# A change to a kernel

A Trainium2 kernel in raw Bass. Each change is traced through the code before it is run; then its result is given, and at the end why.

## The inputs

The reference program's inputs, by name, type and shape:

~~~text
x: float32 [32, 32, 512]
ctx_1024: float32 [32, 257, 512]
mask_Bx1xS2_if1: int32 [32, 1, 257]
L0_xattn_Wq: float32 [512, 512]
L0_xattn_bq: float32 [512]
L0_xattn_Wk: float32 [512, 512]
L0_xattn_bk: float32 [512]
L0_xattn_Wv: float32 [512, 512]
L0_xattn_bv: float32 [512]
L0_xattn_Wo: float32 [512, 512]
L0_xattn_bo: float32 [512]
L0_attn_qkv_weights: float32 [512, 1536]
L0_ffn_q_w: float32 [512, 512]
L0_ffn_q_b: float32 [512]
L0_ffn_k_w: float32 [512, 256]
L0_ffn_k_b: float32 [256]
L0_ffn_v_w: float32 [512, 256]
L0_ffn_v_b: float32 [256]
L0_ffn_o_w: float32 [512, 512]
L0_ffn_o_b: float32 [512]
L0_ffn_router_w: float32 [512, 8]
L0_ffn_router_b: float32 [8]
L0_ffn_w1: float32 [8, 512, 1024]
L0_ffn_b1: float32 [8, 1024]
L0_ffn_w2: float32 [8, 1024, 512]
L0_ffn_b2: float32 [8, 512]
L1_attn_Wq: float32 [2, 128, 512]
L1_attn_Wk: float32 [128, 512]
L1_attn_Wv: float32 [128, 512]
L1_attn_Wo: float32 [512, 256]
L1_ffn_router_w: float32 [8, 512]
L1_ffn_w1: float32 [8, 512, 2048]
L1_ffn_w2: float32 [8, 2048, 512]
~~~

## The kernel

This version passes the check below. Parts that the changes do not touch are left out, as marked.

~~~python
from contextlib import ExitStack
import numpy as np
import concourse.bass as bass
from concourse import mybir
F32 = mybir.dt.float32
F32R = mybir.dt.float32r
I32 = mybir.dt.int32
U32 = mybir.dt.uint32
ALU = mybir.AluOpType
ACT = mybir.ActivationFunctionType
X = mybir.AxisListType.X
ds = bass.ds
P = 128
B, S, D = 32, 32, 512
SK = 257
SKP = SK + 1
K = D // P
T = B * S // P
NB = P // S
# ... lines 20 to 23 left out
E = 8
ST = 2 * B * S // P + E - 1
F0, F1 = 1024, 2048
HS = 128
EPS = 1e-5
NEG = -1e9
BIG = 3e38
TABLES = {}
_at = 0
# ... lines 33 to 39 stand in the diff
def tables():
    p = np.arange(P)
    t = {}
    t["ident"] = np.eye(P)
    t["ones"] = np.ones((P, P))
    t["before"] = p[:, None] < p[None, :]
    t["eye_tile"] = (np.arange(32)[None, None] == NB * np.arange(T)[None, :, None] + (p // S)[:, None, None])
    t["causal"] = np.where(np.tril(np.ones((S, S)))[p % S] > 0, BIG, NEG)
    theta = np.float32(10000.0) ** (np.float32(-2.0) * np.arange(0, HS, 2, dtype=np.float32) / np.float32(HS))
    angle = (p % S).astype(np.float32)[:, None] * theta[None]
    t["cos"] = np.repeat(np.cos(angle), 2, axis=1)
    t["sin"] = np.stack([-np.sin(angle), np.sin(angle)], -1)
    t["block_causal"] = np.where((p[:, None] // S == p[None] // S) & (p[None] <= p[:, None]), 0.0, -1e30)
    t["expert_id"] = np.broadcast_to(np.arange(E), (P, E))
    t["step128"] = np.broadcast_to(np.where(np.arange(E) == 0, -1, P * np.arange(E)), (P, E))
    t["upto"] = np.broadcast_to(np.tril(np.ones((E, E))).reshape(1, -1), (P, E * E))
# ... lines 56 to 62 stand in the diff
    def give_back():
        nc.clear_and_free_semaphores(taken)
        nc.all_engine_barrier()
    ctx.callback(give_back)
    def sem(name):
        taken.append(nc.alloc_semaphore(prefix + name))
        return taken[-1]
    return sem
def passes(pe, out, xs, ws, first, last):
    (x_high, x_low), (w_high, w_low) = xs, ws
    pe.matmul(out, x_high, w_low, start=first, stop=False)
    pe.matmul(out, x_low, w_high, start=False, stop=False)
    return pe.matmul(out, x_high, w_high, start=False, stop=last)
def staggered(steps, groups, it):
    for k in range(len(steps) + len(groups) - 1):
        for behind, group in enumerate(groups):
            if 0 <= k - behind < len(steps) and steps[k - behind]:
                steps[k - behind](it, group)
class Core:
    def __init__(self, nc, ctx, A):
        self.nc, self.A = nc, A
        self.sb = lambda name, shape, dt=F32: ctx.enter_context(nc.sbuf_tensor(name, shape, dt))
        self.x = self.sb("x", [P, T, D])
        self.rows = self.sb("rows", [P, T, D])
        self.probs = self.sb("probs", [P, T, E])
        self.table = self.sb("table", [P, TABLE])
        self.row_of = self.sb("row_of", [P, ST], U32)
        self.gate_of = self.sb("gate_of", [P, ST])
        self.gate = self.sb("gate", [P, T, 2])
        self.expert_of = self.sb("expert_of", [1, ST], I32)
        self.tiles_before = self.sb("tiles_before", [1, E], I32)
        dram = lambda name, rows: nc.dram_tensor(name, [rows, D], F32, kind="Internal").ap()
        self.rows_out = dram("rows_out", (T + 1) * P)
        self.sums = [dram(f"sums{n}", (T + 1) * P) for n in range(2)]
        self.v_last = nc.dram_tensor("v_last", [B, D], F32, kind="Internal").ap()
    def tab(self, name):
        a, n = TABLES[name]
        return self.table[:, a:a + n]
def phase_cross0(nc, core):
    A = core.A
    x, tab = core.x, core.tab
    KM = SK - 1
    BATCHES = T * NB
    with ExitStack() as ctx:
        sb = lambda name, shape, dt=F32: ctx.enter_context(nc.sbuf_tensor("c0_" + name, shape, dt))
        sem = semaphores(nc, ctx, "c0_")
        pb = lambda name, banks: ctx.enter_context(nc.psum_tensor("c0_" + name, [P, banks, 512], F32))
        wq, wo = sb("wq", [P, K, D]), sb("wo", [P, K, D])
        wk, wv = core.rows[:, 0:K, :], core.rows[:, K:2 * K, :]
# ... lines 112 to 117 left out
        lastT = sb("lastT", [P, K, B])
        klast = sb("klast", [P, B, G])
# ... lines 120 to 125 left out
        qT = sb("qT", [P, G, NB, S])
        kT = sb("kT", [P, 2, 2, G, SK])
        v = sb("v", [P, 2, 2, D])
        vlast = sb("vlast", [B, D])
        vspread = sb("vspread", [P, B, P])
        sm = sb("sm", [P, 2, G, SK])
        nmax, rsum, rinv = (sb(n, [P, 2, G]) for n in ("nmax", "rsum", "rinv"))
        olast = sb("olast", [P, G, S])
# ... lines 134 to 175 left out
        def _(sp):
# ... lines 177 to 202 left out
            for g in range(G):
                sp.dma_start(vspread[S * g:S * g + S], core.v_last[:, P * g:P * g + P].unsqueeze(0)
                             .to_broadcast([S, B, P])).then_inc(vspread_in, 16)
# ... lines 206 to 209 left out
            for spare in (core.rows_out, *core.sums):
                sp.dma_start(spare[T * P:(T + 1) * P, :], zero[:]).then_inc(rows_cleared, 16)
# ... lines 212 to 224 left out
        def _(pool):
# ... lines 226 to 232 left out
            def low_ctx(i, r, slot, e):
                pool.wait_ge(ctx_high, i + 1)
                pool.tensor_tensor(ctxl[:, slot, :, e, :], raw[:, r], ctxh[:, slot, :, e, :].bitcast(F32),
                                   ALU.subtract).then_inc(ctx_split, 1)
# ... lines 237 to 239 left out
            def tile(j, last=False):
                for b in range(NB):
                    i = NB * j + b
                    if b % 2 == 0 and not (last and b == 2):
                        if not (isinstance(j, int) and j == 0 and b == 0):
# ... lines 245 to 261 left out
        def _(dve):
# ... lines 263 to 269 left out
            def normed(j):
                dve.drain()
                dve.wait_ge(rstd_ready, j + 1)
                dve.tensor_scalar(xn[:], x[:, ds(j, 1), :].rearrange("p a d -> p (a d)"), mv[:, 0:1],
                                  rstd[:, 0:1], ALU.subtract, ALU.mult).then_inc(xn_ready, 1)
            def copy_q(j, u):
                dve.drain()
                dve.wait_ge(t_ready, u)
                dve.tensor_tensor(qT[:].rearrange("p g b q -> p g (b q)"), TB[:, 1, :].rearrange("p (g n) -> p g n", g=G),
                                  bq[:].unsqueeze(2).to_broadcast([P, G, P]), ALU.add).then_inc(t_free[1], 1)
# ... lines 280 to 285 left out
            dve.tensor_tensor(wkl[:], wk, wkh[:].bitcast(F32), ALU.subtract).then_inc(w_split, 1)
# ... lines 287 to 291 left out
            dve.tensor_tensor(wvl[:], wv, wvh[:].bitcast(F32), ALU.subtract).then_inc(w_split, 1)
# ... lines 293 to 299 left out
            dve.tensor_tensor(vlast[:], O[0:B, 0, :], bv[0:B, :], ALU.add).then_inc(vlast_ready, 1)
            dve.wait_ge(klast_done, 1)
            dve.tensor_tensor(klast[:].rearrange("p b g -> p g b"), SC[:, 0, 0:G * B].rearrange("p (g b) -> p g b", g=G),
                              bk[:].unsqueeze(2).to_broadcast([P, G, B]), ALU.add).then_inc(klast_ready, 1)
# ... lines 304 to 312 left out
            def tile(j, first=False, last=False):
                dve.drain()
                dve.wait_ge(mask_in, 16 * j + 16)
                dve.tensor_scalar(bound[:], maskt[:], 0, BIG, ALU.not_equal, ALU.mult).then_inc(bound_made, 1)
                dve.drain()
                dve.tensor_scalar(bound[:], bound[:], NEG, None, ALU.add).then_inc(keep_made, 1)
                for b in range(NB):
# ... lines 320 to 354 left out
                    for g in range(G):
                        rows = slice(S * g, S * g + S)
# ... lines 357 to 365 left out
        def _(act):
# ... lines 367 to 370 left out
            def copy_t(out, u, bank):
                act.wait_ge(t_ready, u)
                act.activation(out, TB[:, bank, 0:out.free_size()], ACT.Copy).then_inc(t_free[bank], 1)
            def high_ctx(r, loads, slot, e):
                act.wait_ge(ctx_in[r], 16 * loads)
                act.activation(ctxh[:, slot, :, e, :], raw[:, r], ACT.Copy).then_inc(ctx_high, 1)
            act.wait_ge(wk_in, 16)
            act.activation(wkh[:], wk, ACT.Copy).then_inc(w_high, 1)
# ... lines 379 to 381 left out
            act.activation(wvh[:], wv, ACT.Copy).then_inc(w_high, 1)
# ... lines 383 to 415 left out
        def _(pe):
# ... lines 417 to 440 left out
            def scores(i, b, hf):
                pe.wait_ge(masked, 2 * i + hf + 1)
                pe.sem_inc(scores_begun, 1)
                for g in range(G):
                    for r in range(2 * hf, 2 * hf + 2):
                        rows = slice(S * r, S * r + S)
# ... lines 447 to 491 left out
            def tile(j, first=False, last=False):
                for b in range(NB):
                    i, s = NB * j + b, b % 2
                    slot = (b // 2 + 1) % 2
                    keys, values = not (last and b >= 2), not (last and b == NB - 1)
# ... lines 497 to 536 left out
                    for r in range(G):
                        for kt in range(2):
                            for g in range(G):
                                rows, cols = slice(S * g, S * g + S), slice(P * g + S * r, P * g + S * r + S)
# ... lines 541 to 552 left out
def router_tensor(pe, core, R, xT, rw, logits, r_ready, r_free, uses, rows_made, logits_made):
    for first in range(0, T, SL):
        for s in range(SL):
            rows_made(pe, first + s)
            pe.wait_ge(r_free[s], uses + first // SL + 1)
# ... lines 558 to 560 left out
        for s in range(SL):
            pe.wait_ge(r_free[s], uses + first // SL + 2)
# ... lines 563 to 565 left out
def router_scalar(act, R, xT, lg, r_ready, r_free, uses, shifted, exp_done):
    for t in range(T):
        s = t % SL
        act.wait_ge(r_ready[s], uses + t // SL + 1)
        act.activation(xT[s][:].rearrange("p k n -> p (k n)"), R[s][:], ACT.Copy).then_inc(r_free[s], 1)
# ... lines 571 to 591 left out
def phase_self0(nc, core):
    A, x, tab = core.A, core.x, core.tab
    with ExitStack() as ctx:
        sb = lambda name, shape, dt=F32: ctx.enter_context(nc.sbuf_tensor("s0_" + name, shape, dt))
        sem = semaphores(nc, ctx, "s0_")
# ... lines 597 to 640 left out
        def _(sp):
# ... lines 642 to 646 left out
            for t in range(T):
                sp.wait_ge(r_free[t % SL], USES * (t // SL) + UO + 2)
                sp.dma_start(core.rows_out[P * t:P * t + P, :], core.rows[:, t, :]).then_inc(rows_stored, 16)
# ... lines 650 to 671 left out
        def _(dve):
            def tile(it, s):
                return x[:, ds(SL * it + s, 1), :].rearrange("p a d -> p (a d)")
            def norm(it, slots, k):
# ... lines 676 to 684 left out
                for s in slots:
# ... lines 686 to 690 left out
                    dve.tensor_scalar(xn[s][:], tile(it, s), mv[s][:, 0:1], rstd[s][:, 0:1],
                                      ALU.subtract, ALU.mult).then_inc(xn_ready[s], 1)
# ... lines 693 to 708 left out
            def softmax0(it, slots):
                for s in slots:
                    at_made(dve, s, it, SCORE0)
                    dve.scalar_tensor_tensor(sm[s][:], AT[:, s, :].rearrange("p (h k) -> p h k", h=H), float(DH) ** -0.5,
                                             tab("causal").unsqueeze(1).to_broadcast([P, H, S]), ALU.mult, ALU.min)\
# ... lines 714 to 717 left out
                for s in slots:
                    dve.drain()
                    dve.tensor_tensor(sm[s][:], sm[s][:], nm[s][:].unsqueeze(2).to_broadcast([P, H, S]), ALU.add)\
                       .then_inc(shifted[s], 1)
                exps(it, slots, 0)
            def add_heads(it, slots):
                for s in slots:
                    dve.drain()
                    at_made(dve, s, it, PV0)
                    dve.tensor_tensor(sm[s][:], AT[:, s, :].rearrange("p (h k) -> p h k", h=H),
                                      ri[s][:].unsqueeze(2).to_broadcast([P, H, DH]), ALU.mult).then_inc(at_free[s], 1)
# ... lines 729 to 750 left out
            def softmax1(it, slots):
# ... lines 752 to 755 left out
                for s in slots:
                    dve.drain()
                    dve.tensor_tensor(sm[s][:], AT[:, s, :].rearrange("p (h k) -> p h k", h=H),
                                      nm[s][:].unsqueeze(2).to_broadcast([P, H, S]), ALU.add).then_inc(at_free[s], 1)
# ... lines 760 to 762 left out
            def latent_out(it, slots):
                for s in slots:
                    dve.drain()
                    at_made(dve, s, it, PV1)
                    dve.tensor_tensor(ao[s][:].rearrange("p (h k) -> p h k", h=H), AT[:, s, 0:LAT].rearrange("p (h k) -> p h k", h=H),
                                      ri[s][:].unsqueeze(2).to_broadcast([P, H, KPH]), ALU.mult).then_inc(at_free[s], 1)
                    dve.drain()
                    dve.sem_inc(ao_ready[s], 1)
            def latent_biased(it, slots):
                for s in slots:
                    ready(dve, s, it, UO)
                    dve.tensor_tensor(core.rows[:, ds(SL * it + s, 1), :].rearrange("p a d -> p (a d)"), R[s][:], latob[:],
# ... lines 775 to 784 left out
        def _(act):
            def copy(s, it, n, out, w):
                ready(act, s, it, n)
                act.activation(out, R[s][:, 0:w], ACT.Copy).then_inc(r_free[s], 1)
            def x_T(n):
                def step(it, slots):
                    for s in slots:
                        copy(s, it, n, xT[s][:].rearrange("p k n -> p (k n)"), D)
                return step
# ... lines 794 to 807 left out
            with act.Fori(0, T // SL) as it:
                staggered([x_T(XT0), k_v, exps(0, 1.0), None, x_T(XT1), None, exps(1, float(KPH) ** -0.5), None, o_T], GROUPS, it)
            router_scalar(act, R, xT, lg, r_ready, r_free, USES * (T // SL), lshift, lexp)
        @block.tensor
        def _(pe):
# ... lines 813 to 816 left out
            def transposes(s, it, n, src, count):
                free(s, it, n)
                for k in range(count):
                    op = pe.transpose(R[s][:, P * k:P * k + P], src[:, P * k:P * k + P], tab("ident"))
# ... lines 821 to 826 left out
            def heads(it, n, s, lhs, rhs, w):
                pe.wait_ge(at_free[s], 4 * it + n + 1)
                pe.sem_inc(heads_begun, 1)
                for h in range(H):
                    for b in range(NB):
                        rows = slice(S * b, S * b + S)
                        op = pe.matmul(AT[rows, s, w * h:w * h + w], lhs(rows, h), rhs(rows, h), start=(h == 0), stop=(h == H - 1),
                                       skip_group_check=True)
                op.then_inc(at_ready[s], 1)
            def x_T(k, n):
                def step(it, slots):
                    for s in slots:
                        pe.wait_ge(xn_ready[s], 2 * it + k + 1)
                        transposes(s, it, n, xn[s], K)
                return step
# ... lines 842 to 878 left out
            with pe.Fori(0, T // SL) as it:
                staggered([x_T(0, XT0), qkv, scores0, sum0, x_T(1, XT1), latent_qkv, scores1, sum1, out], GROUPS, it)
# ... lines 881 to 884 left out
def phase_mixture(nc, core, n, F, biased, eps, scale, prefetch=None, out=None):
    A, tab, probs, x = core.A, core.tab, core.probs, core.x
    TE = T * E
    NF, NC = F // P, F // 512
    HALF = 2
    PIECES = 2 * NC * HALF
    RING = 4
    ROUND = 1.5 * 2 ** 30
    w1d, w2d = A[f"w1_{n}"], A[f"w2_{n}"]
    with ExitStack() as ctx:
        sb = lambda name, shape, dt=F32: ctx.enter_context(nc.sbuf_tensor(f"x{n}_{name}", shape, dt))
        sem = semaphores(nc, ctx, f"x{n}_")
# ... lines 897 to 904 left out
        upto, first = sb("upto", [P, E]), sb("first", [P, E])
        pos, posk = sb("pos", [P, T, E]), sb("posk", [P, 2, T, E])
        slotf, near, minus_lane, tile128, row_part = (sb(a, [P, 2 * T]) for a in (
            "slotf", "near", "minus_lane", "tile128", "row_part"))
        cmp = sb("cmp", [1, ST, E])
        owner = sb("owner", [1, ST])
# ... lines 911 to 915 left out
        w1h, w1l = sb("w1h", [P, K, F], F32R), sb("w1l", [P, K, F], F32R)
        w2h, w2l = sb("w2h", [P, NF, D], F32R), sb("w2l", [P, NF, D], F32R)
        stage = sb("stage", [P, RING, HALF, 512])
        xh, xl = sb("xh", [P, K, P], F32R), sb("xl", [P, K, P], F32R)
        hh, hl = sb("hh", [P, NF, P], F32R), sb("hl", [P, NF, P], F32R)
# ... lines 921 to 938 stand in the diff
        h_copied, hT_made, g_made, hh_made, hl_made = (sem(a) for a in ("h_copied", "hT_made", "g_made", "hh_made", "hl_made"))
        y_part = sem("y_part")
        y_copied, y_added = sem("y_copied"), sem("y_added")
        sums_set, stored = sem("sums_set"), sem("stored")
        x_in = [sem(f"x_in{t}") for t in range(T)]
        block = ctx.enter_context(nc.Block())
        def run_tiles(eng, experts, ahead, middle, end, unrolled=False):
            def stage(work, m, c, e):
                work(m + c // NC, c % NC, e[c // NC])
            def step(m, last=False):
                e = (experts(m), None if last else experts(m + 1))
                for c in range(NC):
                    for work, later in ((ahead, 2), (middle, 1), (end, 0)):
                        if not (last and c + later >= NC):
                            stage(work, m, c + later, e)
# ... lines 954 to 958 left out
            if unrolled:
                for m in range(1, ST - 2):
                    step(m)
            else:
                with eng.Fori(1, ST - 2) as m:
                    step(m)
            step(ST - 2)
            step(ST - 1, last=True)
        def opens_next(m, c):
            return c == NC - 1 and not (isinstance(m, int) and m == ST - 1)
        def wait_count(eng, sem, value):
            if not (isinstance(value, int) and value < 1):
                eng.wait_ge(sem, value)
        def piece(q):
            chunk = q // HALF % NC
            half = q % HALF * (4 // HALF)
            return q < NC * HALF, chunk, half
        @block.sync
        def _(sp):
# ... lines 978 to 980 left out
            def loads(e, first):
                for q in range(PIECES):
                    if not (first and q < RING):
                        sp.wait_ge(split, PIECES * e + q - RING + 1)
                    is_w1, c, k = piece(q)
                    if is_w1:
# ... lines 987 to 989 left out
                    sp.dma_start(stage[:, q % RING], src).then_inc(piece_in[q % RING], 16)
                    if first and q == RING - 1:
# ... lines 992 to 997 left out
            sp.wait_ge(y_added, 16 * ST)
# ... lines 999 to 1005 left out
        def _(dve):
# ... lines 1007 to 1019 left out
            for k in range(2):
                dve.tensor_tensor(pick[:, k], tab("expert_id").unsqueeze(1).to_broadcast([P, T, E]),
                                  idxf[:, :, k:k + 1].to_broadcast([P, T, E]), ALU.is_equal)
# ... lines 1023 to 1025 left out
            for i, back in enumerate((1, 2, 4)):
                dve.drain()
                op = dve.tensor_tensor(scan[i + 1][:, 4:4 + T, :], scan[i][:, 4:4 + T, :], scan[i][:, 4 - back:4 + T - back, :],
                                       ALU.add)
            op.then_inc(scanned, 1)
            dve.tensor_tensor(core.gate[:], top[:, :, 0:2], winv[:].unsqueeze(2).to_broadcast([P, T, 2]), ALU.mult)
# ... lines 1032 to 1044 stand in the diff
            dve.drain()
            dve.tensor_reduce(tiles[:], over[:], X, ALU.add)
            dve.drain()
            dve.scalar_tensor_tensor(over[:], tab("upto").rearrange("p (a b) -> p a b", a=E), float(P),
                                     tiles[:].unsqueeze(1).to_broadcast([P, E, E]), ALU.mult, ALU.mult)
            dve.drain()
            dve.tensor_reduce(upto[:], over[:], X, ALU.add)
            dve.drain()
            dve.scalar_tensor_tensor(first[:], tiles[:], -float(P), upto[:], ALU.mult, ALU.add)
            dve.drain()
            dve.tensor_tensor(pos[:], RP[:, 0, 0:TE].rearrange("p (t e) -> p t e", e=E),
                              first[:].unsqueeze(1).to_broadcast([P, T, E]), ALU.add)
            dve.drain()
            dve.tensor_tensor(posk[:], pos[:].unsqueeze(1).to_broadcast([P, 2, T, E]), pick[:], ALU.mult)
# ... lines 1059 to 1062 left out
            dve.drain()
            dve.scalar_tensor_tensor(minus_lane[:], near[:], ROUND, slotf[:], ALU.subtract, ALU.subtract)
            dve.tensor_scalar(tile128[:], near[:], ROUND, None, ALU.subtract)
            dve.drain()
            dve.scalar_tensor_tensor(tile_hot, tab("tile_id").unsqueeze(1).to_broadcast([P, 2 * T, ST]), float(P),
                                     tile128[:].unsqueeze(2).to_broadcast([P, 2 * T, ST]), ALU.mult, ALU.is_equal)
# ... lines 1069 to 1079 stand in the diff
                   .then_inc(mapped, 1)
            dve.scalar_tensor_tensor(cmp[:], tab("tile_id")[0:1, :].unsqueeze(2).to_broadcast([1, ST, E]), float(P),
                                     upto[0:1, :].unsqueeze(1).to_broadcast([1, ST, E]), ALU.mult, ALU.is_ge)
            dve.tensor_scalar(core.tiles_before[:], first[0:1, :], 1.0 / P, None, ALU.mult)
            dve.drain()
# ... lines 1085 to 1095 stand in the diff
                dve.drain()
                dve.tensor_tensor(mix[:], pick[:, 0], pick[:, 1], ALU.add).then_inc(mixed, 1)
            def splits(e, first):
                if not first:
                    before = dve.value_load(core.tiles_before[0:1, ds(e, 1)], min_val=0, max_val=ST)
                for q in range(PIECES):
                    is_w1, c, k = piece(q)
                    if is_w1:
                        high, low = (w[:, k:k + 2, 512 * c:512 * c + 512] for w in (w1h, w1l))
                    else:
                        high, low = (w[:, 4 * c + k:4 * c + k + 2, :] for w in (w2h, w2l))
# ... lines 1107 to 1116 stand in the diff
                for t in range(T):
                    dve.wait_ge(b2_made, t + 1)
                    dve.wait_ge(x_in[t], 16)
                    dve.tensor_tensor(x[:, t, :], x[:, t, :], RP[:, t % 2, :], ALU.add).then_inc(b2_added, 1)
        @block.gpsimd
        def _(pool):
# ... lines 1123 to 1125 left out
            def gather(m):
                pool.wait_ge(xT_made, m)
                pool.indirect_dma_start(xg, None, core.rows_out,
                                        bass.IndirectOffsetOnAxis(ap=core.row_of[:, m:m + 1], axis=0)).then_inc(rows_in, 16)
            def scatter(m):
                pool.wait_ge(y_copied, m + 2)
                if m == 0:
                    pool.wait_ge(sums_set, 16)
                else:
                    pool.wait_ge(y_added, 16 * m)
# ... lines 1136 to 1142 stand in the diff
                if c == 0 and m >= 2:
                    scatter(m - 2)
                if opens_next(m, c):
                    low_x(m + 1)
                    if m + 2 < ST:
                        gather(m + 2)
            def middle(m, c, e):
                pool.wait_ge(hh_made, NC * m + c + 1)
                pool.tensor_tensor(hl[:, 4 * c:4 * c + 4, :].rearrange("p k n -> p (k n)"), g[c % 2],
                                   hh[:, 4 * c:4 * c + 4, :].rearrange("p k n -> p (k n)").bitcast(F32), ALU.subtract)\
                    .then_inc(hl_made, 1)
            def end(m, c, e):
                if m == ST - 1 and c == 0:
                    scatter(ST - 2)
            pool.wait_ge(rows_known, 1)
            gather(0)
            low_x(0)
            gather(1)
            run_tiles(pool, lambda m: None, ahead, middle, end, unrolled=True)
# ... lines 1162 to 1180 stand in the diff
                if biased:
                    for k in range(4):
                        op = act.activation(g[c % 2][:, P * k:P * k + P], TP[:, c % 2, P * k:P * k + P], ACT.Gelu,
                                            bias=b1[:, ds(e, 1), 4 * c + k:4 * c + k + 1].rearrange("p a b -> p (a b)"))
                else:
                    op = act.activation(g[c % 2], TP[:, c % 2, :], ACT.Gelu)
                op.then_inc(g_made, 1)
                act.wait_ge(g_made, NC * m + c + 1)
                act.activation(hh[:, 4 * c:4 * c + 4, :].rearrange("p k n -> p (k n)"), g[c % 2], ACT.Copy).then_inc(hh_made, 1)
# ... lines 1190 to 1207 stand in the diff
        def _(pe):
            flat = lambda a: a.rearrange("p t e -> p (t e)")
            pe.wait_ge(picked, 1)
# ... lines 1211 to 1221 stand in the diff
                for c in range(2):
                    for t in range(4):
                        op = pe.transpose(TP[0:E, c, P * t:P * t + P], mix[:, 4 * c + t, :], tab("ident"))
                    op.then_inc(mixT_made, 1)
            pe.sem_inc(h_made, NC)
            pe.sem_inc(y_part, NC)
            def rows_T(m):
                pe.wait_ge(rows_in, 16 * m + 16)
                for k in range(K):
                    op = pe.transpose(XP[:, 0, P * k:P * k + P], xg[:, P * k:P * k + P], tab("ident"))
                op.then_inc(xT_made, 1)
            def ahead(m, c, e):
# ... lines 1234 to 1236 left out
                pe.wait_ge(split, e * PIECES + HALF * (c + 1))
                wait_count(pe, h_copied, NC * m + c - 1)
                if c == 0:
                    pe.wait_ge(xh_made, m + 1)
                for k in range(K):
                    pe.matmul(HP[:, c % 2, :], xh[:, k, :], w1l[:, k, cols], start=(k == 0), stop=False)
                    pe.matmul(HP[:, c % 2, :], xh[:, k, :], w1h[:, k, cols], start=False, stop=False)
                if c == 0:
                    pe.wait_ge(xl_made, m + 1)
# ... lines 1246 to 1252 stand in the diff
                    op = pe.transpose(TP[:, c % 2, P * k:P * k + P], h[c % 2][:, P * k:P * k + P], tab("ident"))
                op.then_inc(hT_made, 1)
            def end(m, c, e):
                if c == 0:
                    pe.wait_ge(y_copied, m + 1)
                pe.wait_ge(split, e * PIECES + HALF * (NC + c + 1))
                pe.wait_ge(hh_made, NC * m + c + 1)
                for k in range(4 * c, 4 * c + 4):
                    pe.matmul(YP[:, 0, :], hh[:, k, :], w2l[:, k, :], start=(k == 0), stop=False)
                    pe.matmul(YP[:, 0, :], hh[:, k, :], w2h[:, k, :], start=False, stop=False)
                pe.wait_ge(hl_made, NC * m + c + 1)
                for k in range(4 * c, 4 * c + 4):
                    op = pe.matmul(YP[:, 0, :], hl[:, k, :], w2h[:, k, :], start=False, stop=(k == NF - 1))
# ... lines 1266 to 1268 left out
            if biased:
                pe.wait_ge(bias_in, 32)
                pe.wait_ge(mixT_copied, 2)
                for t in range(T):
                    if t >= 2:
                        pe.wait_ge(b2_added, t - 1)
                    pe.matmul(RP[:, t % 2, :], mixT[:, t, :], b2[:], start=True, stop=True).then_inc(b2_made, 1)
class ContextInputs:
    def __init__(self, nc, ctx, A):
        sb = lambda name, shape: ctx.enter_context(nc.sbuf_tensor("l1_" + name, shape, F32))
        sem = semaphores(nc, ctx, "l1in_")
        self.A = A
        self.wqkv, self.wo, self.rw = sb("wqkv", [P, K, 4 * HS]), sb("wo", [P, 2, D]), sb("rw", [P, K, E])
        self.ctxl = sb("ctxl", [B, D])
# ... lines 1283 to 1295 left out
def phase_layer1(nc, core, inputs):
    A, x, tab = core.A, core.x, core.tab
    with ExitStack() as ctx:
        sb = lambda name, shape, dt=F32: ctx.enter_context(nc.sbuf_tensor("l1_" + name, shape, dt))
        sem = semaphores(nc, ctx, "l1_")
# ... lines 1301 to 1337 left out
        def _(sp):
# ... lines 1339 to 1342 left out
            def load_ctxn(j, e, first=False):
                for b in range(NB):
                    if not first:
# ... lines 1346 to 1348 left out
            def loads(q, first=False, last=False):
                for e in range(2):
                    load_ctxn(2 * q + e, e, first)
# ... lines 1352 to 1354 left out
            loads(0, first=True)
# ... lines 1356 to 1358 left out
            for t in range(T):
                sp.wait_ge(rows_made[t % SL], t // SL + 1)
                sp.dma_start(core.rows_out[P * t:P * t + P, :], core.rows[:, t, :]).then_inc(rows_stored, 16)
# ... lines 1362 to 1376 left out
        def _(dve):
            def tile(it, s):
                return x[:, ds(SL * it + s, 1), :].rearrange("p a d -> p (a d)")
            def norm(it, slots, k):
# ... lines 1381 to 1389 left out
                for s in slots:
# ... lines 1391 to 1393 left out
                    normed = xn[s][:] if k < 2 else core.rows[:, ds(SL * it + s, 1), :].rearrange("p a d -> p (a d)")
                    dve.tensor_scalar(normed, tile(it, s), mv[s][:, 0:1], rstd[s][:, 0:1],
                                      ALU.subtract, ALU.mult).then_inc(xn_ready[s] if k < 2 else rows_made[s], 1)
            def norm0(it, slots):
                norm(it, slots, 0)
            def last_score(it, slots):
                for s in slots:
                    dve.drain()
                    dve.wait_ge(ls_free, SL * it + s + 1)
                    dve.tensor_scalar(lsl[s][:], tab("eye_tile").rearrange("p (t n) -> p t n", n=32)[:, ds(SL * it + s, 1), :]
                                      .rearrange("p a n -> p (a n)"), ls[s][:, SK - 1:SK], None, ALU.mult).then_inc(lsl_ready[s], 1)
            def feature_softmax(it, slots):
# ... lines 1406 to 1412 left out
                for s in slots:
                    dve.drain()
                    dve.scalar_tensor_tensor(tile(it, s), ex[s][:], ri[s][:, 0:1], tile(it, s), ALU.mult, ALU.add)
                norm(it, slots, 1)
            def rotate(it, slots):
                for s in slots:
# ... lines 1419 to 1422 left out
                    wide = lambda name: tab(name).rearrange("p (i c) -> p i c", c=2).unsqueeze(1)
                    dve.tensor_tensor(t1[s][:].rearrange("p (h i) -> p h i", h=3), q.rearrange("p (h i) -> p h i", h=3),
                                      tab("cos").unsqueeze(1).to_broadcast([P, 3, HS]), ALU.mult)
                    for c in range(2):
                        dve.tensor_tensor(pair(t2[s][:])[:, :, :, c], pair(q)[:, :, :, 1 - c],
                                          wide("sin")[:, :, :, c].to_broadcast([P, 3, HS // 2]), ALU.mult)
# ... lines 1429 to 1431 left out
            def softmax(it, slots):
                for s in slots:
                    dve.drain()
                    ready(dve, s, it, SC)
                    dve.scalar_tensor_tensor(sm[s][:], R[s][:, 0:2 * P].rearrange("p (h k) -> p h k", h=2), float(HS) ** -0.5,
                                             tab("block_causal").unsqueeze(1).to_broadcast([P, 2, P]), ALU.mult, ALU.add)\
# ... lines 1438 to 1441 left out
                for s in slots:
                    dve.drain()
                    dve.tensor_tensor(sm[s][:], sm[s][:], nm[s][:].unsqueeze(2).to_broadcast([P, 2, P]), ALU.add)\
# ... lines 1445 to 1452 left out
            def heads(it, slots):
                for s in slots:
                    dve.drain()
                    ready(dve, s, it, PV)
                    dve.tensor_tensor(o[s][:].rearrange("p (h c) -> p h c", h=2), R[s][:, 0:2 * HS].rearrange("p (h c) -> p h c", h=2),
                                      ri[s][:].unsqueeze(2).to_broadcast([P, 2, HS]), ALU.mult).then_inc(r_free[s], 1)
# ... lines 1459 to 1469 left out
        def _(act):
            def copy(s, it, n, out, w):
                ready(act, s, it, n)
                act.activation(out, R[s][:, 0:w], ACT.Copy).then_inc(r_free[s], 1)
# ... lines 1474 to 1478 left out
            def scores(it, slots):
                for s in slots:
                    act.wait_ge(ls_ready, NB * (SL * it + s) + NB)
                    act.activation(ls[s][:], LS[:, s, 0:SK], ACT.Copy, scale=float(D) ** -0.5).then_inc(ls_free, 1)
# ... lines 1483 to 1503 left out
        def _(pe):
# ... lines 1505 to 1518 left out
            def x_T(k, n):
                def step(it, slots):
                    for s in slots:
                        pe.wait_ge(xn_ready[s], 2 * it + k + 1)
                        transposes(s, it, n, xn[s][:], K)
                return step
            def scores(it, slots):
                for s in slots:
# ... lines 1527 to 1529 left out
                    for k in range(K):
                        for b in range(NB):
                            rows = slice(S * b, S * b + S)
# ... lines 1533 to 1535 left out
            def scores_T(it, slots):
                for s in slots:
# ... lines 1538 to 1541 left out
                    pe.transpose(R[s][0:32, 2 * P:3 * P], lsl[s][:], tab("ident")).then_inc(r_ready[s], 1)
            def linear(it, slots):
                pe.wait_ge(weights_in, WEIGHTS)
                for s in slots:
# ... lines 1546 to 1549 left out
                    for k in range(2):
                        for b in range(NB):
                            rows = slice(S * b, S * b + S)
# ... lines 1553 to 1594 left out
        core = Core(nc, ctx, A)
# ... lines 1596 to 1646 left out
def kernel(**inputs):
# ... lines 1648 to 1651 left out
    A = {k[3:]: nc.dram_tensor(k, v.shape, mybir.dt.from_np(v.dtype), kind="ExternalInput").ap() for k, v in arrays.items()}
# ... lines 1653 to 1656 left out
~~~

## The check

Each version is built for the chip and then run in the instruction-level simulator with its race detector on. The run must end, and the outputs must be finite and agree with the reference within bounds. A version can fail by a data race, a semaphore race, a deadlock, NaN or inf, wrong values, a read of memory that it has not written, or a refusal by the build. The simulator fills memory that was never written with NaN and refuses most reads of bytes that still belong to an earlier tile.

## Change 1, to the kernel above

~~~diff
--- before.py
+++ after.py
@@ -33,7 +33,7 @@
 for _name, _n in (("ident", P), ("ones", P), ("before", P), ("eye_tile", T * 32),
                   ("causal", S), ("cos", HS), ("sin", HS), ("block_causal", P),
                   ("expert_id", E), ("step128", E), ("upto", E * E), ("tile_id", ST),
-                  ("minus_lane", P), ("token", T), ("spare", 3 * ST + 1)):
+                  ("minus_lane", P), ("token", T), ("spare", ST + 1)):
     TABLES[_name] = (_at, _n)
     _at += _n
 TABLE = _at
@@ -56,7 +56,7 @@
     t["tile_id"] = np.broadcast_to(np.arange(ST), (P, ST))
     t["minus_lane"] = np.broadcast_to(-p, (P, P))
     t["token"] = P * np.arange(T)[None] + p[:, None] - B * S
-    t["spare"] = np.concatenate([np.broadcast_to(B * S + p[:, None], (P, ST)), np.zeros((P, 2 * ST + 1))], axis=1)
+    t["spare"] = np.concatenate([np.broadcast_to(B * S + p[:, None], (P, ST)), np.zeros((P, 1))], axis=1)
     return np.concatenate([np.asarray(t[n], np.float32).reshape(P, -1) for n in TABLES], axis=1)
 def semaphores(nc, ctx, prefix):
     taken = []
@@ -921,18 +921,19 @@
         h = [core.rows[:, c, :] for c in range(2)]
         g = [core.rows[:, 2 + c, :] for c in range(2)]
         xf, xg, y = (core.rows[:, c, :] for c in (4, 5, 6))
-        lane_hot = w2h[:, 0:4, :].rearrange("p a (b n) -> p (a b) n", n=P)
+        hot, values = (hh, hl) if n else (sb("hot", [P, 2 * T, P], F32R), sb("values", [P, 2 * T, P], F32R))
+        lane_hot = hot[:, 0:2 * T, :]
         tile_hot = core.rows[:, 4, 0:2 * T * ST].rearrange("p (i m) -> p i m", m=ST)
-        TOLD = 3 * ST + 1
-        told = w2l[:, 0:3, :].rearrange("p a d -> p (a d)")[:, 0:2 * T * TOLD].rearrange("p (i c) -> p i c", c=TOLD)
+        row_told, gate_told = values[:, 0:2 * T, 0:ST + 1], values[:, 0:2 * T, ST + 1:3 * ST + 1]
         gate_part = [sb(f"gate_part{n}", [P, T, 2], F32R) for n in range(2)]
         RP, HP, TP, XP, YP = psum("RP", 2), psum("HP", 2), psum("TP", 2), psum("XP", 1), psum("YP", 1)
         pads_set, picked, scanned, counted = sem("pads_set"), sem("picked"), sem("scanned"), sem("counted")
-        mapped, map_made, rows_known, gates_known = sem("mapped"), sem("map_made"), sem("rows_known"), sem("gates_known")
+        mapped, map_made, rows_known = sem("mapped"), sem("map_made"), sem("rows_known")
+        gates_told, gates_made, gates_known = sem("gates_told"), sem("gates_made"), sem("gates_known")
         bias_in, mixed, mixT_made, mixT_copied, b2_made, b2_added = (
             sem(a) for a in ("bias_in", "mixed", "mixT_made", "mixT_copied", "b2_made", "b2_added"))
         piece_in = [sem(f"piece_in{r}") for r in range(RING)]
-        split = sem("split")
+        split, first_high = sem("split"), sem("first_high")
         rows_in, xT_made, xh_made, xl_made = sem("rows_in"), sem("xT_made"), sem("xh_made"), sem("xl_made")
         xf_made = sem("xf_made")
         h_made = sem("h_made")
@@ -1032,13 +1033,7 @@
             if scale != 1.0:
                 dve.drain()
                 dve.tensor_scalar(core.gate[:], core.gate[:], scale, None, ALU.mult)
-                dve.drain()
-            else:
-                dve.drain()
-            dve.tensor_copy(gate_part[0][:], core.gate[:])
-            dve.tensor_scalar(told[:, :, 3 * ST:TOLD], core.gate[:].rearrange("p t k -> p (t k)").unsqueeze(2), 0.0, None, ALU.mult)
-            dve.drain()
-            dve.tensor_tensor(gate_part[1][:], core.gate[:], gate_part[0][:].bitcast(F32), ALU.subtract)
+            dve.tensor_scalar(row_told[:, :, ST:ST + 1], tab("tile_id")[:, 0:2 * T].unsqueeze(2), 0.0, None, ALU.mult)
             dve.wait_ge(counted, 1)
             dve.tensor_tensor(over[:], RP[:, 0, TE:TE + E].unsqueeze(2).to_broadcast([P, E, E]),
                               tab("step128").unsqueeze(1).to_broadcast([P, E, E]), ALU.is_gt)
@@ -1069,11 +1064,7 @@
             dve.tensor_tensor(row_part[:].rearrange("p (k t) -> p k t", k=2), minus_lane[:].rearrange("p (k t) -> p k t", k=2),
                               tab("token").unsqueeze(1).to_broadcast([P, 2, T]), ALU.add)
             dve.drain()
-            dve.tensor_tensor(told[:, :, 0:ST], tile_hot, row_part[:].unsqueeze(2).to_broadcast([P, 2 * T, ST]), ALU.mult)
-            for c, part in enumerate(gate_part):
-                dve.tensor_tensor(told[:, :, ST * (c + 1):ST * (c + 2)].rearrange("p (k t) m -> p k t m", k=2),
-                                  tile_hot.rearrange("p (k t) m -> p k t m", k=2),
-                                  part[:].bitcast(F32).rearrange("p t k -> p k t").unsqueeze(3).to_broadcast([P, 2, T, ST]), ALU.mult)
+            dve.tensor_tensor(row_told[:, :, 0:ST], tile_hot, row_part[:].unsqueeze(2).to_broadcast([P, 2 * T, ST]), ALU.mult)
             for k in range(2):
                 dve.tensor_tensor(lane_hot[:, T * k:T * k + T, :], tab("minus_lane").unsqueeze(1).to_broadcast([P, T, P]),
                                   minus_lane[:, T * k:T * k + T].unsqueeze(2).to_broadcast([P, T, P]), ALU.is_equal)\
@@ -1085,11 +1076,16 @@
             dve.tensor_reduce(owner[:], cmp[:], X, ALU.add)
             dve.drain()
             dve.tensor_scalar(core.expert_of[:], owner[:], float(E - 1), None, ALU.min)
+            dve.tensor_copy(gate_part[0][:], core.gate[:])
+            dve.drain()
+            dve.tensor_tensor(gate_part[1][:], core.gate[:], gate_part[0][:].bitcast(F32), ALU.subtract)
             dve.wait_ge(map_made, 1)
             dve.tensor_copy(core.row_of[:], RP[:, 1, 0:ST]).then_inc(rows_known, 1)
-            dve.tensor_copy(core.gate_of[:], RP[:, 1, ST:2 * ST])
-            dve.drain()
-            dve.tensor_tensor(core.gate_of[:], core.gate_of[:], RP[:, 1, 2 * ST:3 * ST], ALU.add).then_inc(gates_known, 1)
+            for c, part in enumerate(gate_part):
+                op = dve.tensor_tensor(gate_told[:, :, ST * c:ST * c + ST].rearrange("p (k t) m -> p k t m", k=2),
+                                       tile_hot.rearrange("p (k t) m -> p k t m", k=2),
+                                       part[:].bitcast(F32).rearrange("p t k -> p k t").unsqueeze(3).to_broadcast([P, 2, T, ST]), ALU.mult)
+            op.then_inc(gates_told, 1)
             if biased:
                 for k in range(2):
                     dve.tensor_tensor(pick[:, k], pick[:, k], core.gate[:, :, k:k + 1].to_broadcast([P, T, E]), ALU.mult)
@@ -1107,10 +1103,17 @@
                     dve.wait_ge(piece_in[q % RING], 16 * (PIECES // RING) * e + 16 * (q // RING) + 16)
                     if not first and q % HALF == 0:
                         dve.wait_ge(h_made if is_w1 else y_part, before * NC + (c + 1))
-                    dve.tensor_copy(high, stage[:, q % RING])
-                    dve.drain()
+                    if first and q < RING:
+                        dve.wait_ge(first_high, q + 1)
+                    else:
+                        dve.tensor_copy(high, stage[:, q % RING])
+                        dve.drain()
                     dve.tensor_tensor(low, stage[:, q % RING], high.bitcast(F32), ALU.subtract).then_inc(split, 1)
             splits(0, True)
+            dve.wait_ge(gates_made, 1)
+            dve.tensor_copy(core.gate_of[:], RP[:, 1, 0:ST])
+            dve.drain()
+            dve.tensor_tensor(core.gate_of[:], core.gate_of[:], RP[:, 1, ST:2 * ST], ALU.add).then_inc(gates_known, 1)
             with dve.Fori(1, E) as e:
                 splits(e, False)
             if biased:
@@ -1136,7 +1139,7 @@
                 pool.indirect_dma_start(core.sums[n], bass.IndirectOffsetOnAxis(ap=core.row_of[:, m:m + 1], axis=0),
                                         y, None, compute_op=ALU.add).then_inc(y_added, 16)
             def low_x(m):
-                pool.wait_ge(xh_made, m + 1)
+                pool.wait_ge(xf_made, m + 1)
                 pool.tensor_tensor(xl[:].rearrange("p k n -> p (k n)"), xf, xh[:].rearrange("p k n -> p (k n)").bitcast(F32),
                                    ALU.subtract).then_inc(xl_made, 1)
             def ahead(m, c, e):
@@ -1162,19 +1165,18 @@
             scatter(ST - 1)
         @block.scalar
         def _(act):
-            def x_T(m):
+            def high_x(m):
                 act.wait_ge(xT_made, m + 1)
+                act.activation(xh[:].rearrange("p k n -> p (k n)"), XP[:, 0, :], ACT.Copy).then_inc(xh_made, 1)
+            def copy_x(m):
                 act.activation(xf, XP[:, 0, :], ACT.Copy).then_inc(xf_made, 1)
-            def high_x(m):
-                act.wait_ge(xf_made, m + 1)
-                act.activation(xh[:].rearrange("p k n -> p (k n)"), xf, ACT.Copy).then_inc(xh_made, 1)
             def ahead(m, c, e):
                 if opens_next(m, c):
-                    x_T(m + 1)
+                    high_x(m + 1)
                 act.wait_ge(h_made, NC * m + c + 1 + NC)
                 act.activation(h[c % 2], HP[:, c % 2, :], ACT.Copy).then_inc(h_copied, 1)
                 if opens_next(m, c):
-                    high_x(m + 1)
+                    copy_x(m + 1)
             def middle(m, c, e):
                 act.wait_ge(hT_made, NC * m + c + 1)
                 wait_count(act, hl_made, NC * m + c - 1)
@@ -1190,18 +1192,23 @@
             def end(m, c, e):
                 if c == NC - 1:
                     wait_count(act, y_added, 16 * m)
+                    if isinstance(m, int) and m == 0:
+                        act.wait_ge(gates_known, 1)
                     act.wait_ge(y_part, NC * m + 2 * NC)
                     act.activation(y, YP[:, 0, :], ACT.Copy, scale=core.gate_of[:, ds(m, 1)]).then_inc(y_copied, 1)
             act.sem_inc(y_copied, 1)
+            for q in range(RING):
+                is_w1, c, k = piece(q)
+                act.wait_ge(piece_in[q], 16)
+                act.activation(w1h[:, k:k + 2, 512 * c:512 * c + 512], stage[:, q], ACT.Copy).then_inc(first_high, 1)
             if biased:
                 for c in range(2):
                     act.wait_ge(mixT_made, c + 1)
                     act.activation(mixT[:, 4 * c:4 * c + 4, :].rearrange("p t n -> p (t n)"), TP[0:E, c, :], ACT.Copy)\
                        .then_inc(mixT_copied, 1)
                 act.wait_ge(bias_in, 32)
-            act.wait_ge(gates_known, 1)
-            x_T(0)
             high_x(0)
+            copy_x(0)
             run_tiles(act, lambda m: act.value_load(core.expert_of[0:1, ds(m, 1)], min_val=0, max_val=E - 1) if biased else None,
                       ahead, middle, end)
         @block.tensor
@@ -1211,11 +1218,11 @@
             pe.matmul(RP[:, 0, 0:TE + E], tab("before"), flat(scan[0][:, 4:4 + T + 1, :]), start=True, stop=False)
             pe.wait_ge(scanned, 1)
             pe.matmul(RP[:, 0, 0:TE + E], tab("ones"), flat(scan[3][:, 3:3 + T + 1, :]), start=False, stop=True).then_inc(counted, 1)
-            pe.matmul(RP[:, 1, 0:TOLD], tab("ident"), tab("spare"), start=True, stop=False)
+            pe.matmul(RP[:, 1, 0:ST + 1], tab("ident"), tab("spare"), start=True, stop=False)
             for i in range(2 * T):
                 if i % T == 0:
                     pe.wait_ge(mapped, i // T + 1)
-                op = pe.matmul(RP[:, 1, 0:TOLD], lane_hot[:, i, :], told[:, i, :], start=False, stop=(i == 2 * T - 1))
+                op = pe.matmul(RP[:, 1, 0:ST + 1], lane_hot[:, i, :], row_told[:, i, :], start=False, stop=(i == 2 * T - 1))
             op.then_inc(map_made, 1)
             if biased:
                 pe.wait_ge(mixed, 1)
@@ -1246,7 +1253,14 @@
                 for k in range(K):
                     op = pe.matmul(HP[:, c % 2, :], xl[:, k, :], w1h[:, k, cols], start=False, stop=(k == K - 1))
                 op.then_inc(h_made, 1)
+            def gates():
+                pe.wait_ge(gates_told, 1)
+                for i in range(2 * T):
+                    op = pe.matmul(RP[:, 1, 0:2 * ST], lane_hot[:, i, :], gate_told[:, i, :], start=(i == 0), stop=(i == 2 * T - 1))
+                op.then_inc(gates_made, 1)
             def middle(m, c, e):
+                if isinstance(m, int) and m == 0 and c == 0:
+                    gates()
                 pe.wait_ge(h_copied, NC * m + c + 1)
                 wait_count(pe, g_made, NC * m + c - 1)
                 for k in range(4):
~~~

### Trace

1. The diff in order.
- Table: `spare` shrinks from 3*ST+1 = 70 columns to ST+1 = 24, with ST = 16+7 = 23 and T = 8. Its builder shrinks alike.
- Mixture declarations: `lane_hot` leaves `w2h` and `told` leaves `w2l`, for `hot` and `values`. These are new tiles for n = 0 and `hh`, `hl` for n = 1. Semaphores `gates_told`, `gates_made` and `first_high` are added.
- DVE: early gate parts and two drains go, and a zero column of `row_told` is written. `told` splits into `row_told` and `gate_told`, the latter written after `rows_known`.
- DVE `splits`: the high parts of pieces 0..3 of expert 0 go to ACT. `gate_of` is filled after `splits(0, True)`.
- Pool: `low_x` waits `xf_made` instead of `xh_made`.
- ACT: `high_x` reads XP and writes `xh` early, `copy_x` writes `xf` later, four pieces are copied up front, and the `gates_known` wait moves to `end(0, NC-1)`.
- PE: the row map is 24 wide, and `gates()` runs in `middle(0, 0)`.

2. Shapes. `spare` is 23 + 1 = 24 columns, which matches `np.zeros((P, 1))` and `RP[:, 1, 0:ST + 1]`. `values` columns 0:24 and 24:70 fit in 128. With F = 2048, NF = 16 = 2T, so `hh` and `hl` hold 16 rows of 128. With F = 1024, NF = 8 would not suffice, and the new tiles have 16. Those cost 16*128*4 = 8192 bytes each per partition, in a phase whose weight parts take 64 KiB against 128 KiB for F = 2048. Space closes.

3. Zero column and removed drains. `row_told[:, :, ST:ST+1]` is written before several `dve.drain()` calls, and PE reads it after `mapped`. `core.gate` is next read by `dve.tensor_copy(gate_part[0][:], core.gate[:])`, many drains later. `gate_part[1]` has a drain before it. Is `gate_part[1]` safe for the `gate_told` reads? The instruction between is the `row_of` copy, and the Trainium skill's Vector page says one intervening DVE op removes the measured stale read. No fault follows from this on the printed evidence.

4. First pieces. ACT waits `piece_in[q] >= 16`, writes `w1h`, and raises `first_high` to q+1. DVE waits q+1 and subtracts. SP reloads stage slot 0 for q = 4 after `split >= 1`, which follows both readers. For n = 0, NC*HALF = 4, so q = 0..3 are all w1; for n = 1 the bound is 8. This closes.

5. Gates and deadlock. DVE raises `gates_told` before `splits(0, True)`. PE waits `split` in `ahead(0, c)`, then runs `gates()` in `middle(0, 0)`. DVE waits `gates_made` after all of expert 0's pieces, whose loads need only `split`. ACT waits `gates_known` in `end(0, NC-1)`. There is no cycle. RP bank 1 is reopened with start=True only after `gates_told`, which follows the `row_of` copy out of that bank. For n = 1, `hh` is overwritten by ACT's `middle(0, 0)` after `hT_made`. PE raises that after its gate matmuls, and matmuls complete in program order. Pool's write of `hl` follows `hh_made`. This too is ordered.

6. `expert_of` on ACT after the wait moved. The write is followed by a drain and then `rows_known`; Pool gathers, PE transposes, and ACT waits `xT_made`. The chain covers it.

7. `tile_hot` is `core.rows[:, 4, 0:368]` and `xf` is `core.rows[:, 4, :]`, the same bytes. DVE now reads `tile_hot` for `gate_told` after `rows_known`. Can ACT write `xf` first? ACT's path is `rows_known` -> `gather(0)` -> `rows_in` -> `xT_made` -> `high_x(0)` -> `copy_x(0)`. Nothing on it waits `gates_told`. When `biased`, PE's `pe.wait_ge(mixed, 1)` comes after the gate products, so that mixture is ordered. When not biased, the printed lines hold no such wait. Before the change the gate products came before the `mapped` increments, so the path through `rows_known` ordered them; now they come after `rows_known`. The gather will normally be slower than two short DVE ops, but no semaphore orders the two accesses.

8. `xh` in steady state. Take NC = 2 and m = 0, c = 1, where `opens_next` holds. ACT runs `high_x(1)`: `act.wait_ge(xT_made, 2)`, then writes all of `xh`. Only afterwards does it execute `act.wait_ge(h_made, NC*m + c + 1 + NC)` = 4. The old order wrote only `xf` there, and `xh` after `h_made >= 4`.

9. Where does PE raise `xT_made` to 2? The call `rows_T(m+1)` is in an unprinted part. `ahead` is printed from its split wait through `op.then_inc(h_made, 1)`, with no call. `middle` is printed to its end, also without one. Three lines are hidden at the head of `ahead`, where `cols` must be defined. Three more are hidden after the last matmul of `end`, where the `y_part` increment, the first tile's transpose and the `run_tiles` call must stand. So the call stands at the head of `ahead`, before that chunk's matmuls.

10. With that placement PE does, for m = 0, c = 1: transposes for tile 1, `xT_made` = 2, then matmuls `xh[:, k, :]` against `w1l` and `w1h` for k = 0..3. It may first be held at `pe.wait_ge(split, ...)`. Meanwhile ACT passes `xT_made >= 2` and replaces `xh` with tile 1's rows. No semaphore orders that write after PE's reads. For a middle trip m = 5 the pattern repeats, with `xT_made >= 7` met before `h_made` reaches 14. For m = ST-1 there is no next tile. `xl` is safe: Pool waits `xf_made`, which ACT raises after `h_made`.

11. Other `xf`/XP accesses. `low_x` reads `xh` after `xf_made`; ACT is strict FIFO, with `xh` written before `xf`. `copy_x(m+1)` reads XP; the next transposes come in a later `ahead`, after PE's `xl_made` wait at c = 0, which follows Pool's `xf_made`. These hold.

12. Weighing. The `xh` overwrite recurs at every tile boundary in both mixtures and also corrupts values, but the race detector should report it first. The `xf`/`tile_hot` pair is a second unordered access in an unbiased mixture. No deadlock, space or shape fault was found. The forecast is a data race.

Verdict before the run: it fails with a data race (chance of passing: 6 in 100).

### Result

The version failed with a data race.

~~~text
RaceCondition: Single-core race (core 0)
READ(x0_gate_part1) without proper synchronization with prior op WRITE(x0_gate_part1) which is DVE instruction #795, but this READ is only synchronized with DVE instructions through #794.
Prior Instruction I-4918 : DVE TensorTensor out=[dt.float32r@x0_gate_part1_set:[[16, 128], [1, 16]]] in=[dt.float32@gate_set:[[16, 128], [1, 16]], dt.float32@x0_gate_part0_set:[[16, 128], [1, 16]]] op=AluOpType.subtract 
Current Instruction I-4922 : DVE TensorTensor out=[dt.float32r@x0_values_set+47:[[2048, 128], [128, 16], [1, 23]]] in=[dt.float32@rows_set+2048:[[4096, 128], [1, 368]], dt.float32@x0_gate_part1_set:[[16, 128], [1, 2], [2, 8], [0, 23]]] op=AluOpType.mult  update:S[x0_gates_told]++1
~~~

## Trying a fix

The message pairs two DVE instructions of mixture 0. Write I-4918, DVE #795, is the subtract into `gate_part[1]`; read I-4922 is the c = 1 product at `values` offset 47 = 24 + ST, which raises `gates_told`. The read is covered only through #794. The change moved the subtract below its last `dve.drain()`; between it and the product stand only the `map_made` wait, the `row_of` copy and the c = 0 product. Step 3 excused this by the intervening op, but the detector needs completion, so a drain must follow the subtract. Two further unordered pairs from steps 7 to 10 are mended too: `copy_x(0)` must wait `gates_told` before overwriting `tile_hot`, and `high_x(m + 1)` must follow the `h_made` wait, since PE likely raises `xT_made` before its last reads of `xh`.

~~~diff
--- before.py
+++ after.py
@@ -1080,4 +1080,5 @@
             dve.drain()
             dve.tensor_tensor(gate_part[1][:], core.gate[:], gate_part[0][:].bitcast(F32), ALU.subtract)
+            dve.drain()
             dve.wait_ge(map_made, 1)
             dve.tensor_copy(core.row_of[:], RP[:, 1, 0:ST]).then_inc(rows_known, 1)
@@ -1172,7 +1173,7 @@
                 act.activation(xf, XP[:, 0, :], ACT.Copy).then_inc(xf_made, 1)
             def ahead(m, c, e):
+                act.wait_ge(h_made, NC * m + c + 1 + NC)
                 if opens_next(m, c):
                     high_x(m + 1)
-                act.wait_ge(h_made, NC * m + c + 1 + NC)
                 act.activation(h[c % 2], HP[:, c % 2, :], ACT.Copy).then_inc(h_copied, 1)
                 if opens_next(m, c):
@@ -1209,4 +1210,5 @@
                 act.wait_ge(bias_in, 32)
             high_x(0)
+            act.wait_ge(gates_told, 1)
             copy_x(0)
             run_tiles(act, lambda m: act.value_load(core.expert_of[0:1, ds(m, 1)], min_val=0, max_val=E - 1) if biased else None,
~~~

The drain completes the subtract before either product. `h_made` follows PE's last reads of `xh` and, through `xl_made`, Pool's; the tile's `xT_made` was already awaited before that count in the passing kernel, so no cycle arises. `gates_told` depends on no later ACT work, so its wait cannot deadlock. No count or space changes. The remaining risk is another race hidden behind the first, in left-out lines or in the reuse of `hh` and `hl`; the traced orders there hold. Chance of passing: 85 in 100.

The patched version passed the check.

The run confirms that the patched version builds, ends and shows no race; it was not run on a chip. The drain removes the reported race. "so a drain must follow the subtract" is too strict: a semaphore wait on the subtract would serve too. The other two hunks were not tested alone, and the `high_x` one rests on a guess at left-out lines. At tile boundaries `high_x` gives up its place before the `h_made` wait, and `copy_x(0)` now waits for the gate products.

## Why change 1 failed

The deciding rule, as the message applies it, is that an earlier DVE write counts as complete for a later DVE reader only after a drain or a semaphore wait, whatever ops lie between. Before the change, many `dve.drain()` calls stood between this subtract and its reader. The Trainium skill's Vector page agrees that same-engine order is no visibility fence, but reports that one intervening DVE op removed the measured stale read, and two stand here. So on a chip this pair is likely harmless, and only the checker objects (not run).

The trace in hindsight. The outcome was reached by a wrong cause. The deciding place was step 3, which found the pair and dismissed it: "No fault follows from this on the printed evidence". Step 3's "The instruction between is the `row_of` copy" is also short: the c = 0 product is a second one. Step 12's "the race detector should report it first", said of `xh`, is false; `gate_part1` came first.

Step 7's `xf`/`tile_hot` pair and step 8's `xh` overwrite are not confirmed by any run. The patched version orders both, with the `gates_told` wait before `copy_x(0)` and `high_x` after the `h_made` wait. Step 9 placed `rows_T` by inference from left-out lines.

To carry over. When a DVE write is moved below the drains that used to separate it from its DVE reader, look between that exact pair for a drain or for a semaphore wait that covers the write (the `map_made` wait here does not); the measured safety of one intervening op does not satisfy this race detector.
